# A change to a kernel

A Trainium2 kernel in Tile. Each change is traced through the code before it is run; then its result is given, and at the end why.

## The inputs

The reference program's inputs, by name, type and shape:

~~~text
L0_attn_x: float32 [2, 1024, 512]
L0_attn_Wq: float32 [512, 512]
L0_attn_bq: float32 [512]
L0_attn_Wk: float32 [128, 512]
L0_attn_bk: float32 [128]
L0_attn_Wv: float32 [128, 512]
L0_attn_bv: float32 [128]
L0_attn_Wo: float32 [512, 512]
L0_attn_bo: float32 [512]
L0_ffn_gate_w: float32 [1408, 512]
L0_ffn_up_w: float32 [1408, 512]
L0_ffn_down_w: float32 [512, 1408]
L0_ffn_gate_s: float32 [1408]
L0_ffn_up_s: float32 [1408]
L0_ffn_down_s: float32 [512]
~~~

## The kernel

This version passes the check below.

~~~python
import math
import concourse.bass as bass
import concourse.tile as tile
from concourse import mybir
from concourse.masks import make_identity
F32 = mybir.dt.float32
I32 = mybir.dt.int32
F32R = mybir.dt.float32r
AF = mybir.ActivationFunctionType
ALU = mybir.AluOpType
AX = mybir.AxisListType
PSUM = bass.MemoryType.PSUM
DRAM = bass.MemoryType.DRAM
P = 128
B, T, D = 2, 1024, 512
HQ, HKV, HD = 32, 8, 16
G = HQ // HKV
E = 32
INTER = 1408
NT = T // P
NC = D // P
NF = INTER // P
W = D + 2 * HKV * HD
QK = D + HKV * HD
KV = D + HKV * HD
HALF = 512
NH = T // HALF
TH = HALF // P
SCALE = 1.0 / math.sqrt(HD)
EPS = 1e-5
UNITS = [(b, qh, g) for b in range(B) for qh in range(NH) for g in range(HKV)]
US = NT
STEPS = len(UNITS) * US
QS = HKV * US
RING = 5
PIECES = 3 * NF
LOW = 0xFFF
LEAD = 12
def attn_ffn_kernel(tc, x, wqkv, bqkv, wo, bo, rope, wg, wu, wd, gs, us, ds, out):
    nc = tc.nc
    def pool(name, bufs=1, **kw):
        return tc.alloc_tile_pool(name=name, bufs=bufs, **kw)
    base = pool("base")
    dram = pool("dram", space=DRAM)
    dram2 = pool("dram2", 2, space=DRAM)
    ap1 = pool("ap1")
    ap2 = pool("ap2", 2)
    ap4 = pool("ap4", 4)
    ap3 = pool("ap3", 3)
    wp = pool("wp", RING, side="right")
    qp1 = pool("qp1", side="right")
    qp2 = pool("qp2", 2, side="right")
    qp4 = pool("qp4", 4, side="right")
    sp4 = pool("sp4", 4, side="right")
    ps_q = pool("ps_q", 4, space=PSUM)
    ps_a0 = pool("ps_a0", 4, space=PSUM)
    psf = [(ps_q, "pf")]
    def bank(name, shape=(P, HALF)):
        p, tag = psf[0]
        return p.tile(list(shape), F32, tag=tag, name=name)
    ident = base.tile([P, P], F32, name="ident")
    make_identity(nc, ident)
    wqkv_sb = qp1.tile([P, NC, W], F32, name="wqkv_sb")
    bcol = qp1.tile([P, QK // P], F32, name="bcol")
    bv_sb = qp1.tile([P, W - KV], F32, name="bv_sb")
    rope_sb = qp1.tile([P, NT, 2, HD], F32, name="rope_sb")
    XS = {}
    def load_x(b, t):
        if b == 0:
            if t % TH == 0:
                XS["first"] = ap3.tile([P, TH, D], F32, tag="prob", name="xs0")
            XS[b, t] = XS["first"][:, t % TH, :]
        else:
            XS[b, t] = qp4.tile([P, D], F32, tag="xs", name="xs")
        nc.sync.dma_start(out=XS[b, t], in_=x[b, t * P : (t + 1) * P, :])
    def load_wqkv(n0, n1):
        nc.sync.dma_start(out=wqkv_sb[:, :, n0:n1], in_=wqkv[:, :, n0:n1])
    nc.sync.dma_start(out=rope_sb, in_=rope)
    for t in range(TH):
        load_x(0, t)
    for t in range(TH, NT):
        load_x(0, t)
    load_wqkv(D, KV)
    nc.sync.dma_start(out=bcol, in_=bqkv[:, 0:QK].rearrange("o (m p) -> p (o m)", p=P))
    load_wqkv(0, P)
    load_wqkv(KV, W)
    nc.sync.dma_start(out=bv_sb, in_=bqkv[:, KV:W].to_broadcast([P, W - KV]))
    load_wqkv(P, D)
    wo_sb = base.tile([P, NC, D], F32, name="wo_sb")
    bo_sb = base.tile([P, D], F32, name="bo_sb")
    dsb = base.tile([P, D], F32, name="dsb")
    gst = base.tile([P, NF], F32, name="gst")
    ust = base.tile([P, NF], F32, name="ust")
    gs2 = base.tile([P, NF], F32, name="gs2")
    mhalf = base.tile([P, 1], F32, name="mhalf")
    nc.gpsimd.memset(mhalf, -0.5)
    def load_weights():
        nc.sync.dma_start(out=wo_sb, in_=wo)
        nc.sync.dma_start(out=bo_sb, in_=bo.to_broadcast([P, D]))
        nc.sync.dma_start(out=dsb, in_=ds.to_broadcast([P, D]))
        nc.sync.dma_start(out=gst, in_=gs)
        nc.sync.dma_start(out=ust, in_=us)
        nc.gpsimd.tensor_scalar(gs2, gst, 0.5, None, ALU.mult)
    qT, kT = [], []
    for b in range(B):
        qT_b = dram.tile([NH, 2, 2 * D, HALF], F32, name=f"qT{b}")
        kT_b = dram.tile([2 * HKV * HD, T], F32, name=f"kT{b}")
        qT.append(qT_b)
        kT.append(kT_b)
    x1d = dram.tile([B * T, D], F32, name="x1d")
    vas, mts = [], []
    for b in range(B):
        va = ap1.tile([P, NT, HKV, HD, 2], F32, name=f"va{b}")
        nc.gpsimd.memset(va, 1.0)
        vas.append(va)
    ones = ap1.tile([P, P], F32R, name="ones")
    nc.gpsimd.memset(ones.bitcast(F32), 1.0)
    for i in range(2):
        mt = ap1.tile([P, HALF], F32R, name=f"mt{i}")
        nc.gpsimd.memset(mt.bitcast(F32), 0.0)
        mts.append(mt)
    wsd = dram.tile([PIECES, P, D], F32, name="wsd")
    low = ap1.tile([P, D], I32, name="low")
    flag = base.tile([1, 1], I32, name="flag")
    nc.gpsimd.memset(low, 0)
    SW, SR = {}, {}
    def piece_load(i):
        if i >= PIECES:
            return
        SW[i] = sp4.tile([P, D], F32, tag="sw", name="sw")
        if i < 2 * NF:
            f, up = divmod(i, 2)
            nc.sync.dma_start(
                out=SW[i].rearrange("p (c n) -> p c n", n=P),
                in_=(wu if up else wg)[:, :, f * P : (f + 1) * P],
            )
        else:
            nc.sync.dma_start(out=SW[i], in_=wd[:, i - 2 * NF, :])
    def piece_round(i):
        w = SW.pop(i)
        SR[i] = sp4.tile([P, D], F32R, tag="sr", name="sr")
        nc.scalar.copy(SR[i], w)
        nc.vector.scalar_tensor_tensor(
            low, w.bitcast(I32), LOW, low, ALU.bitwise_and, ALU.bitwise_or
        )
    def piece_store(i):
        nc.sync.dma_start(out=wsd[i], in_=SR.pop(i).bitcast(F32))
    def low_flag():
        red = ap1.tile([P, 1], I32, name="red")
        fl = dram.tile([P, 1], I32, name="fl")
        flr = ap1.tile([1, P], I32, name="flr")
        nc.vector.tensor_reduce(red, low, AX.X, ALU.max)
        nc.sync.dma_start(out=fl, in_=red)
        nc.sync.dma_start(out=flr, in_=fl.rearrange("p o -> o p"))
        after(4, lambda: nc.vector.tensor_reduce(flag, flr, AX.X, ALU.max))
    later = {}
    early = {}
    now = [0]
    def after(n, f):
        later.setdefault(now[0] + n, []).append(f)
    XT, QB = {}, {}
    swap = [(i ^ (HD // 2)) for i in range(E)]
    cosT = qp1.tile([P, T], F32, name="cosT")
    sinT = qp1.tile([P, T], F32, name="sinT")
    def rope_turn():
        rep = qp1.tile([P, NT * 2, P // HD, HD], F32, name="rep")
        nc.vector.tensor_copy(
            rep,
            rope_sb.rearrange("p t s d -> p (t s) d")
            .unsqueeze(2)
            .to_broadcast([P, NT * 2, P // HD, HD]),
        )
        for i, tab in enumerate((cosT, sinT)):
            for half in range(NH):
                pt = bank("pt")
                for t in range(TH):
                    row = rep[:, (half * TH + t) * 2 + i, :, :]
                    nc.tensor.transpose(
                        pt[:, t * P : (t + 1) * P],
                        row.rearrange("p h d -> p (h d)"),
                        ident,
                    )
                nc.scalar.copy(tab[:, half * HALF : (half + 1) * HALF], pt)
    def x_turn(b, t):
        half = t // TH
        if t % TH == 0:
            XT[b, half] = qp2.tile([P, NC, HALF], F32, tag="xT", name="xT")
        xs = XS.pop((b, t))
        pt = bank("pt", (P, NC, P))
        for c in range(NC):
            nc.tensor.transpose(pt[:, c, :], xs[:, c * P : (c + 1) * P], ident)
        to = XT[b, half][:, :, (t % TH) * P : (t % TH + 1) * P]
        if b == 0 and t % 2:
            nc.vector.tensor_copy(to, pt)
        else:
            nc.scalar.copy(to, pt)
    def qk_block(b, half, m, c0=0, c1=NC, fast=False):
        if c0 == 0:
            QB["p"] = bank("pq")
        pq = QB["p"]
        for c in range(c0, c1):
            nc.tensor.matmul(
                pq,
                wqkv_sb[:, c, m * P : (m + 1) * P],
                XT[b, half][:, c, :],
                start=c == 0,
                stop=c == NC - 1,
            )
        if c1 < NC:
            return
        ns = slice(half * HALF, (half + 1) * HALF)
        q = qp2.tile([P, HALF], F32, tag="q", name="q")
        rot = qp1.tile([P, HALF], F32, tag="rot", name="rot")
        t1 = qp1.tile([P, HALF], F32, tag="t1", name="t1")
        hi = qp2.tile([P, HALF], F32R, tag="hi", name="hi")
        lo = qp2.tile([P, HALF], F32R, tag="lo", name="lo")
        nc.scalar.activation(q, pq, AF.Identity, bias=bcol[:, m : m + 1])
        e = nc.vector if fast else nc.gpsimd
        nc.gpsimd.tensor_tensor(t1, q, cosT[:, ns], ALU.mult)
        def rest():
            nc.vector.stream_shuffle(rot, q, swap)
            e.tensor_tensor(rot, rot, sinT[:, ns], ALU.mult)
            e.tensor_tensor(t1, t1, rot, ALU.add)
            (nc.scalar.copy if fast else nc.gpsimd.tensor_copy)(hi, t1)
            e.tensor_tensor(lo, t1, hi.bitcast(F32), ALU.subtract)
        def store():
            for i, h in enumerate((hi, lo)):
                if m == D // P:
                    nc.sync.dma_start(
                        out=kT[b].rearrange("(p r) n -> p r n", r=2)[:, i, ns], in_=h.bitcast(F32)
                    )
                else:
                    nc.sync.dma_start(
                        out=qT[b][half, i, m * 2 * P : (m + 1) * 2 * P, :].rearrange(
                            "(p r) n -> p r n", r=2
                        ),
                        in_=h.bitcast(F32).unsqueeze(1).to_broadcast([P, 2, HALF]),
                    )
        if fast:
            rest()
            store()
        else:
            after(1, rest)
            after(3, store)
    def v_block(b, half):
        pv = bank("pv", (P, TH, HKV * HD))
        for t in range(TH):
            for c in range(NC):
                nc.tensor.matmul(
                    pv[:, t, :],
                    XT[b, half][:, c, t * P : (t + 1) * P],
                    wqkv_sb[:, c, KV:W],
                    start=c == 0,
                    stop=c == NC - 1,
                )
        nc.vector.tensor_tensor(
            vas[b][:, half * TH : (half + 1) * TH, :, :, 0],
            pv.rearrange("p t (g d) -> p t g d", d=HD),
            bv_sb.rearrange("p (g d) -> p g d", d=HD).unsqueeze(1).to_broadcast([P, TH, HKV, HD]),
            ALU.add,
        )
    KS, QH, QL, MX = {}, {}, {}, {}
    def prep(u):
        b, qh, g = UNITS[u]
        KS[u] = ap3.tile([P, T], F32R, tag="KS", name="KS")
        QH[u] = ap3.tile([P, HALF], F32R, tag="QH", name="QH")
        QL[u] = ap3.tile([P, HALF], F32R, tag="QL", name="QL")
        for j in range(G):
            nc.sync.dma_start(
                out=KS[u][j * E : (j + 1) * E, :].bitcast(F32), in_=kT[b][g * E : (g + 1) * E, :]
            )
        for i, op in enumerate((QH[u], QL[u])):
            nc.sync.dma_start(out=op.bitcast(F32), in_=qT[b][qh, i, g * P : (g + 1) * P, :])
    PA, PB = {}, {}
    def max_pass(n, j, i):
        u, s = divmod(n, US)
        t, half = divmod(s, NH)
        if u not in MX:
            MX[u] = ap2.tile([P, TH, G, NH], F32, tag="mx", name="mx")
        r = slice(j * E, (j + 1) * E)
        if i == 0:
            PA[n, j] = ps_a[0].tile([P, HALF], F32, tag="pa", name="pa")
        nc.tensor.matmul(
            PA[n, j],
            (QH, QL)[i][u][r, t * P : (t + 1) * P],
            KS[u][r, half * HALF : (half + 1) * HALF],
            start=i == 0,
            stop=i == 1,
        )
        if i == 1:
            nc.vector.tensor_reduce(MX[u][:, t, j, half : half + 1], PA.pop((n, j)), AX.X, ALU.max)
    def max_rows(u):
        neg = ap2.tile([P, TH, G], F32, tag="neg", name="neg")
        nc.vector.tensor_reduce(neg, MX.pop(u), AX.X, ALU.max, negate=True)
        mm = ap2.tile([P, G, 2, TH], F32R, tag="mm", name="mm")
        hi, lo = (mm[:, :, i, :].rearrange("p j t -> p t j") for i in range(2))
        nc.vector.tensor_copy(hi, neg)
        nc.vector.tensor_tensor(lo, neg, hi.bitcast(F32), ALU.subtract)
        mr = ap2.tile([P, E], F32, tag="mr", name="mr")
        nc.vector.transpose(mr, mm.bitcast(F32).rearrange("p j i t -> p (j i t)"))
        md = dram2.tile([E, P], F32, tag="md", name="md")
        for k in range(P // E):
            nc.sync.dma_start(out=md[:, k * E : (k + 1) * E], in_=mr[k * E : (k + 1) * E, :])
        rows = md.rearrange("(j i t) n -> i j (t n)", j=G, i=2)
        for i in range(2):
            nc.sync.dma_start(out=mts[u % 2][i : P : E, :].bitcast(F32), in_=rows[i])
    def exp_pass(n, j, i, prob, alone=False):
        u, kc = divmod(n, US)
        r = slice(j * E, (j + 1) * E)
        if i == 0:
            pa = alone and (j == G - 1) != (n % 2)
            PB[n, j] = (ps_a[0] if pa else ps_b).tile(
                [P, HALF], F32, tag="pa" if pa else "pb", name="pb"
            )
        nc.tensor.matmul(
            PB[n, j],
            ones[r, :] if i == 2 else KS[u][r, kc * P : (kc + 1) * P],
            (QH[u], QL[u], mts[u % 2])[i][r, :],
            start=i == 0,
            stop=i == 2,
        )
        if i == 2:
            nc.scalar.activation(prob[:, j, :], PB.pop((n, j)), AF.Exp, scale=SCALE)
    PV, PVN, NUM = {}, {}, {}
    def av(n, prob):
        u, kc = divmod(n, US)
        b, qh, g = UNITS[u]
        done = PVN[u] = PVN.get(u, -1) + 1
        if done == 0:
            PV[u] = ps_v.tile([P, HALF], F32, tag="pv", name="pv")
        for j in range(G):
            nc.tensor.matmul(
                PV[u][j * E : (j + 1) * E, :],
                vas[b][:, kc, g, :, :].rearrange("p d o -> p (d o)"),
                prob[:, j, :],
                start=done == 0,
                stop=done == US - 1,
            )
        if done == US - 1:
            unit_out(u)
    def unit_out(u):
        b, qh, g = UNITS[u]
        q = u // HKV
        o = ap1.tile([P, HALF], F32, tag="o", name="o")
        nc.scalar.copy(o, PV.pop(u))
        if g % 2 == 0:
            NUM[q, g // 2] = ap4.tile([P, HALF], F32, tag="num", name="num")
            NUM["den"] = ap1.tile([P, HALF], F32, tag="den", name="den")
        num, den = NUM[q, g // 2], NUM["den"]
        r0 = (g % 2) * G * HD
        rows = slice(r0, r0 + G * HD)
        nc.sync.dma_start(out=num[rows, :], in_=o[0:P:2, :])
        nc.sync.dma_start(out=den[rows, :], in_=o[1:P:2, :])
        if g % 2:
            c = now[0] // 2
            for k in range(TH):
                ns = slice(k * P, (k + 1) * P)
                f = lambda ns=ns: nc.vector.reciprocal(den[:, ns], den[:, ns])
                if g == HKV - 1:
                    after(k // 2 + 1, f)
                else:
                    early.setdefault(c + 2 + k // 2, []).append(f)
            f = lambda: nc.vector.tensor_tensor(num, num, den, ALU.mult)
            if g == HKV - 1:
                after(3, f)
            else:
                early.setdefault(c + 4, []).append(f)
    XQ, FP = {}, {}
    DONE = set()
    LASTQ = B * NH - 1
    def load_residual(q, t):
        b, qh = divmod(q, NH)
        XQ[q, t] = fp5.tile([P, D], F32, tag="xq", name="xq")
        r = qh * TH + t
        nc.sync.dma_start(out=XQ[q, t], in_=x[b, r * P : (r + 1) * P, :])
        nc.gpsimd.tensor_tensor(XQ[q, t], XQ[q, t], bo_sb, ALU.add)
    WT, ASKED = {}, [0]
    def ask_weights(n):
        while ASKED[0] <= min(n, B * NH * 2 * NF - 1):
            i = ASKED[0]
            WT[i] = wp.tile([P, NC, P], F32R, tag="wt", name="wt")
            nc.sync.dma_start(
                out=WT[i].bitcast(F32).rearrange("p c n -> p (c n)"), in_=wsd[i % (2 * NF)]
            )
            ASKED[0] += 1
    def sums(row):
        st = fp2.tile([P, 6], F32, tag="st", name="st")
        mv = fp2.tile([P, 2], F32, tag="mv", name="mv")
        nc.vector.bn_stats(st, row)
        nc.vector.bn_aggr(mv, st)
        rs = fp2.tile([P, 1], F32, tag="rs", name="rs")
        nc.gpsimd.tensor_scalar(rs, mv[:, 1:2], EPS, None, ALU.add)
        nc.gpsimd.tensor_tensor(rs, rs, mhalf, ALU.pow)
        return mv, rs
    def norm(row, e):
        mv, rs = sums(row)
        e.tensor_scalar(row, row, mv[:, 0:1], rs, ALU.subtract, ALU.mult)
    def project(q, t):
        py = bank("py")
        for c in range(NC):
            nc.tensor.matmul(
                py,
                NUM[q, c][:, t * P : (t + 1) * P],
                wo_sb[:, c, :],
                start=c == 0,
                stop=c == NC - 1,
            )
        if q == LASTQ:
            row = XQ[q, t]
            nc.vector.tensor_tensor(row, py, row, ALU.add)
            mv, rs = sums(row)
            after(
                1,
                lambda: nc.vector.tensor_scalar(
                    row, row, mv[:, 0:1], rs, ALU.subtract, ALU.mult
                ),
            )
            return
        nc.vector.tensor_tensor(XQ[q, t], py, XQ[q, t], ALU.add)
        after(1, lambda: norm(XQ[q, t], nc.gpsimd))
    def x1_turn(q, t):
        if t == 0:
            FP["x1"] = [fp1.tile([P, NC, HALF], F32R, tag=f"x1{i}", name=f"x1{i}") for i in "hl"]
        px = bank("px", (P, NC, P))
        for c in range(NC):
            nc.tensor.transpose(px[:, c, :], XQ[q, t][:, c * P : (c + 1) * P], ident)
        hi, lo = (x[:, :, t * P : (t + 1) * P] for x in FP["x1"])
        nc.scalar.copy(hi, px)
        nc.vector.tensor_tensor(lo, px, hi.bitcast(F32), ALU.subtract)
        r = q * TH + t
        nc.sync.dma_start(out=x1d[r * P : (r + 1) * P, :], in_=XQ[q, t])
    def hidden(q, f, up):
        i = (q * NF + f) * 2 + up
        w = WT.pop(i)
        p = bank("pg")
        for c in range(NC):
            for k, x1 in enumerate(FP["x1"]):
                nc.tensor.matmul(
                    p,
                    w[:, c, :],
                    x1[:, c, :],
                    start=c == 0 and k == 0,
                    stop=c == NC - 1 and k == 1,
                )
        ask_weights(i + RING - 1)
        if not up:
            if f == 0:
                FP["h"] = [
                    fp1.tile([P, NF, HALF], F32R, tag=f"h{i}", name=f"h{i}") for i in "hl"
                ]
            th = FP["tmp"].tile([P, HALF], F32, tag="th", name="th")
            z = FP["z"] = FP["tmp"].tile([P, HALF], F32, tag="z", name="z")
            nc.scalar.activation(th, p, AF.Tanh, scale=gs2[:, f : f + 1])
            nc.scalar.mul(z, p, gs2[:, f : f + 1])
            after(
                1, lambda: nc.vector.scalar_tensor_tensor(z, th, 1.0, z, ALU.add, ALU.mult)
            )
            return
        hi, lo = (h[:, f, :] for h in FP["h"])
        z = FP["z"]
        pus = FP["tmp"].tile(
            [P, HALF], F32, tag="pus" if q == LASTQ else "th", name="pus"
        )
        nc.scalar.mul(pus, p, ust[:, f : f + 1])
        def rest():
            nc.gpsimd.tensor_tensor(z, pus, z, ALU.mult)
            if q == LASTQ:
                nc.scalar.copy(hi, z)
                nc.vector.tensor_tensor(lo, z, hi.bitcast(F32), ALU.subtract)
            else:
                nc.gpsimd.tensor_copy(hi, z)
                nc.gpsimd.tensor_tensor(lo, z, hi.bitcast(F32), ALU.subtract)
        after(1, rest)
    def down(q, t, f0=0, f1=NF):
        if f0 == 0:
            FP["d", t] = bank("pd")
        pd = FP["d", t]
        for f in range(f0, f1):
            for k, h in enumerate(FP["h"]):
                nc.tensor.matmul(
                    pd,
                    h[:, f, t * P : (t + 1) * P],
                    wd_sb[:, f, :],
                    start=f == 0 and k == 0,
                    stop=f == NF - 1 and k == 1,
                )
        if f1 < NF:
            return
        ys = fp1.tile([P, D], F32, tag="ys", name="ys")
        if q == LASTQ:
            nc.vector.tensor_tensor(ys, pd, dsb, ALU.mult)
            nc.vector.tensor_tensor(XQ[q, t], ys, XQ[q, t], ALU.add)
            norm(XQ[q, t], nc.vector)
        else:
            nc.scalar.copy(ys, pd)
            nc.gpsimd.tensor_tensor(ys, ys, dsb, ALU.mult)
            nc.gpsimd.tensor_tensor(XQ[q, t], ys, XQ[q, t], ALU.add)
            after(1, lambda: norm(XQ[q, t], nc.gpsimd))
        def store():
            b, qh = divmod(q, NH)
            r = qh * TH + t
            nc.sync.dma_start(out=out[b, r * P : (r + 1) * P, :], in_=XQ.pop((q, t)))
            for i in range(TH):
                if (q + 1, i) not in XQ and q < LASTQ and (q + 1, i) not in DONE:
                    if i <= t + (q + 1 == LASTQ):
                        DONE.add((q + 1, i))
                        load_residual(q + 1, i)
        after(1 if q == LASTQ else 2 if now[0] >= STEPS else 5, store)
    fill = [lambda a=(0, half, m): qk_block(*a) for half, m in ((0, 2), (0, 3))]
    fill += [lambda m=m: qk_block(0, 1, m) for m in range(QK // P - 1)]
    def two_turns(t):
        for i in (t, t + 1):
            x_turn(1, i)
            if i + TH < NT:
                load_x(1, i + TH)
    for half in range(NH):
        fill += [lambda t=half * TH + i: two_turns(t) for i in (0, 2)]
        fill += [lambda a=(1, half, m): qk_block(*a) for m in (QK // P - 1, *range(QK // P - 1))]
        fill.append(lambda half=half: v_block(1, half))
    fill = [(0, f) for f in fill]
    def quarter(q):
        first = (q + 1) * QS // 2 + 3
        fs = [lambda t=t: (project(q, t), project(q, t + 1)) for t in (0, 2)]
        fs += [lambda t=t: (x1_turn(q, t), x1_turn(q, t + 1)) for t in (0, 2)]
        for f in range(NF):
            for up in (0, 1):
                fs.append(lambda a=(q, f, up): hidden(*a))
        downs = [(t, 0, NF) for t in range(TH)]
        if q == LASTQ:
            downs[:2] = [(0, 0, NF - 1), (1, 0, NF - 1), (0, NF - 1, NF), (1, NF - 1, NF)]
        for a in downs:
            fs.append(lambda a=a: down(q, *a))
        return [(first, f) for f in fs]
    PHASES = 4 + 2 * NF + TH
    DOWNS = TH
    order = tc.manual_schedule()
    order.__enter__()
    for t in range(TH):
        x_turn(0, t)
    rope_turn()
    for t in range(TH, NT):
        x_turn(0, t)
    qk_block(0, 0, D // P, fast=True)
    qk_block(0, 1, D // P, fast=True)
    qk_block(0, 0, 0, fast=True)
    for half in range(NH):
        v_block(0, half)
    prep(0)
    prep(1)
    ps_a = [ps_a0]
    for n in range(LEAD):
        now[0] = n - LEAD
        for a in "0a 1a 0b 1b 2a 3a 2b 3b".split():
            max_pass(n, int(a[0]), "ab".index(a[1]))
        for f in later.pop(now[0], ()):
            f()
        if n % US == US - 1:
            max_rows(n // US)
        if n == 2:
            qk_block(0, 0, 1)
        if n == 7:
            prep(2)
    for t in range(4):
        load_x(1, t)
    for p in (ps_a0, ps_q):
        p.release()
    ps_a[0] = pool("ps_a", 4, space=PSUM)
    ps_b = pool("ps_b", 3, space=PSUM)
    ps_v = pool("ps_v", 1, space=PSUM)
    psf[0] = (ps_a[0], "pa")
    load_weights()
    for i in range(4):
        piece_load(i)
    WITH_FILL = """F B2a0 B0a0 A3a1 A1a0 B2b0 B0b0 A3b1 A1b0 B2c0 B0c0 A3a0 B1a1 V0 B1b1 A3b0 A0a0
        B2a1 B1c1 B3a0 A0a1 B2b1 A1a1 B3b0 B2c1 A0b1 A1b1 B3c0 V1 A2a0 A0b0 B1a0 B3a1 A2a1 B0a1 B3b1
        B1b0 A2b0 B0b1 B1c0 B3c1 A2b1 B0c1""".split()
    NO_FILL = """A1a1 A2a0 A1a0 A2b0 B3a0 A1b0 B3b0 B0a0 A1b1 B3c0 B0b0 A3a1 B0c0 V0 B1a0 A0a0 A3b1 B2a1
        B1b0 A0a1 B3a1 B2b1 B1c0 A0b1 B3b1 B2c1 V1 B3c1 B1a1 A0b0 B2a0 B1b1 A3a0 A3b0 B1c1 B2b0 B2c0
        A2a1 A2b1 B0a1 B0b1 B0c1""".split()
    NO_A = """F B0a0 B1a0 B2a0 B3a0 B0b0 B1b0 B2b0 B3b0 B0c0 B1c0 B2c0 B3c0 V0 B0a1 B1a1 B2a1 B3a1 B0b1
        B1b1 B2b1 B3b1 B0c1 B1c1 B2c1 B3c1 V1""".split()
    def v_hook(n):
        now[0] = n
        for f in later.pop(n, ()):
            f()
    before = None
    for c in range(STEPS // 2):
        probs = {}
        pieces = [i for i in (2 * c - 4, 2 * c - 3) if 0 <= i < PIECES]
        for i in pieces:
            piece_round(i)
        if pieces:
            after(1, lambda ps=pieces: [(piece_store(i), piece_load(i + 4)) for i in ps])
        for f in early.pop(c, ()):
            f()
        alone = 2 * c + LEAD >= STEPS
        has_fill = bool(fill) and fill[0][0] <= c
        if c >= (STEPS - QS) // 2:
            has_fill = has_fill and len(fill) > 2
        for s in NO_A if alone else WITH_FILL if has_fill else NO_FILL:
            if s == "F":
                if has_fill:
                    fill.pop(0)[1]()
                    while c < (STEPS - QS) // 2 and (rest := len(fill) % PHASES) and QS // 2 - 1 - c % (QS // 2) < rest < DOWNS:
                        fill.pop(0)[1]()
                continue
            n = 2 * c + int(s[-1])
            if s[0] == "V":
                v_hook(n)
                if before is not None:
                    av(n - 2, before[n - 2])
                continue
            j, i = int(s[1]), "abc".index(s[2])
            if s[0] == "A":
                max_pass(n + LEAD, j, i)
                continue
            if i == 2 and n not in probs:
                probs[n] = ap3.tile([P, G, HALF], F32, tag="prob", name="prob")
            exp_pass(n, j, i, probs.get(n), alone)
        before = probs
        u, s = divmod(2 * c + 1, US)
        if s == US - 1 and u + 3 < len(UNITS):
            prep(u + 3)
        if (2 * c + 1 + LEAD) % US == US - 1 and not alone:
            max_rows((2 * c + 1 + LEAD) // US)
        if c == QS // 2 - 10:
            low_flag()
        if c == QS // 2 - 6:
            sp4.release()
            qp4.release()
            qp2.release()
            qp1.release()
            fp1 = pool("fp1", side="right")
            fp2 = pool("fp2", 2, side="right")
            fp5 = pool("fp5", 5, side="right")
            wd_sb = fp1.tile([P, NF, D], F32R, name="wd_sb")
            nc.sync.dma_start(
                out=wd_sb.bitcast(F32), in_=wsd[2 * NF : PIECES].rearrange("f p n -> p f n")
            )
            FP["tmp"] = fp1
            ask_weights(RING - 1)
            for t in range(TH):
                load_residual(0, t)
            for q in range(B * NH - 1):
                fill.extend(quarter(q))
    for n, prob in sorted(before.items()):
        v_hook(n + 2)
        av(n, prob)
    for p in (ps_v, ps_b, ps_a[0], ap3):
        p.release()
    FP["tmp"] = tp2 = pool("tp2", 2)
    ps_x = pool("ps_x", 8, space=PSUM)
    psf[0] = (ps_x, "px")
    rest = fill[-2:]
    del fill[-2:]
    last = quarter(LASTQ)
    while later:
        v_hook(min(later))
    fill += [rest[0], last[0], rest[1], *last[1:4]]
    n = 2 * STEPS
    def drain():
        nonlocal n
        while fill or later:
            v_hook(n)
            if fill:
                fill.pop(0)[1]()
            n += 1
    drain()
    fill += last[4:]
    drain()
    order.__exit__(None, None, None)
    for p in (ps_x, fp5, fp2, fp1, wp, tp2, ap4, ap2, ap1):
        p.release()
    general = nc.values_load(flag[0:1, 0:1])
    with tc.If(general != 0):
        feed_forward(tc, x1d, wg, wu, wd, gs2, ust, dsb, mhalf, ident, out)
    for p in (dram2, dram, base):
        p.release()
def feed_forward(tc, x1d, wg, wu, wd, gs2, ust, dsb, mhalf, ident, out):
    nc = tc.nc
    one = tc.alloc_tile_pool(name="g_one", bufs=1)
    two = tc.alloc_tile_pool(name="g_two", bufs=2)
    ps = tc.alloc_tile_pool(name="g_ps", bufs=2, space=PSUM)
    wgf = one.tile([P, NC, INTER], F32, name="wgf")
    wuf = one.tile([P, NC, INTER], F32, name="wuf")
    wdf = one.tile([P, NF, D], F32, name="wdf")
    for w, src in ((wgf, wg), (wuf, wu), (wdf, wd)):
        nc.sync.dma_start(out=w, in_=src)
    for q in range(B * NH):
        b, qh = divmod(q, NH)
        rows = one.tile([P, TH, D], F32, tag="rows", name="rows")
        nc.sync.dma_start(
            out=rows, in_=x1d[q * HALF : (q + 1) * HALF, :].rearrange("(t p) d -> p t d", p=P)
        )
        xT = one.tile([P, NC, HALF], F32, tag="xT", name="xT")
        for t in range(TH):
            pt = ps.tile([P, NC, P], F32, tag="pt", name="pt")
            for c in range(NC):
                nc.tensor.transpose(pt[:, c, :], rows[:, t, c * P : (c + 1) * P], ident)
            nc.scalar.copy(xT[:, :, t * P : (t + 1) * P], pt)
        h = one.tile([P, NF, HALF], F32, tag="h", name="h")
        for f in range(NF):
            pgu = []
            for w, tag in ((wgf, "pg"), (wuf, "pu")):
                p = ps.tile([P, HALF], F32, tag=tag, name=tag)
                for c in range(NC):
                    nc.tensor.matmul(
                        p, w[:, c, f * P : (f + 1) * P], xT[:, c, :], start=c == 0, stop=c == NC - 1
                    )
                pgu.append(p)
            th = two.tile([P, HALF], F32, tag="th", name="th")
            z = two.tile([P, HALF], F32, tag="z", name="z")
            nc.scalar.activation(th, pgu[0], AF.Tanh, scale=gs2[:, f : f + 1])
            nc.scalar.mul(z, pgu[0], gs2[:, f : f + 1])
            nc.vector.scalar_tensor_tensor(z, th, 1.0, z, ALU.add, ALU.mult)
            nc.scalar.mul(h[:, f, :], pgu[1], ust[:, f : f + 1])
            nc.gpsimd.tensor_tensor(h[:, f, :], h[:, f, :], z, ALU.mult)
        for t in range(TH):
            pd = ps.tile([P, D], F32, tag="pg", name="pd")
            for f in range(NF):
                nc.tensor.matmul(
                    pd, h[:, f, t * P : (t + 1) * P], wdf[:, f, :], start=f == 0, stop=f == NF - 1
                )
            ys = two.tile([P, D], F32, tag="ys", name="ys")
            nc.vector.tensor_tensor(ys, pd, dsb, ALU.mult)
            nc.vector.tensor_tensor(ys, ys, rows[:, t, :], ALU.add)
            st = two.tile([P, 6], F32, tag="st", name="st")
            mv = two.tile([P, 2], F32, tag="mv", name="mv")
            rs = two.tile([P, 1], F32, tag="rs", name="rs")
            nc.vector.bn_stats(st, ys)
            nc.vector.bn_aggr(mv, st)
            nc.gpsimd.tensor_scalar(rs, mv[:, 1:2], EPS, None, ALU.add)
            nc.gpsimd.tensor_tensor(rs, rs, mhalf, ALU.pow)
            nc.vector.tensor_scalar(ys, ys, mv[:, 0:1], rs, ALU.subtract, ALU.mult)
            r = qh * TH + t
            nc.sync.dma_start(out=out[b, r * P : (r + 1) * P, :], in_=ys)
    for p in (ps, two, one):
        p.release()
def _laid_out(i):
    import numpy as np
    def chunks(w):
        wt = np.asarray(w).T
        return np.ascontiguousarray(wt.reshape(-1, P, wt.shape[1]).transpose(1, 0, 2))
    qkv = [np.asarray(i[f"L0_attn_{k}"]) for k in ("Wq", "Wk", "Wv")]
    bias = [np.asarray(i[f"L0_attn_{k}"]) for k in ("bq", "bk", "bv")]
    inv = (1.0 / np.float32(10000.0) ** (np.arange(0, HD, 2, dtype=np.float32) / np.float32(HD))).astype(
        np.float32
    )
    ang = np.arange(T, dtype=np.float32)[:, None] * inv[None, :]
    cos, sin = np.cos(ang), np.sin(ang)
    rope = np.stack([np.concatenate([cos, cos], 1), np.concatenate([-sin, sin], 1)], 1)
    rope = rope.astype(np.float32).reshape(NT, P, 2, HD).transpose(1, 0, 2, 3)
    return {
        "x": np.asarray(i["L0_attn_x"]),
        "wqkv": chunks(np.concatenate(qkv, 0)),
        "bqkv": np.concatenate(bias)[None, :],
        "wo": chunks(i["L0_attn_Wo"]),
        "bo": np.asarray(i["L0_attn_bo"])[None, :],
        "rope": rope,
        "wg": chunks(i["L0_ffn_gate_w"]),
        "wu": chunks(i["L0_ffn_up_w"]),
        "wd": chunks(i["L0_ffn_down_w"]),
        "gs": np.asarray(i["L0_ffn_gate_s"]).reshape(NF, P).T,
        "us": np.asarray(i["L0_ffn_up_s"]).reshape(NF, P).T,
        "ds": np.asarray(i["L0_ffn_down_s"])[None, :],
    }
def kernel(**inputs):
    import numpy as np
    import concourse.bacc as bacc
    from concourse.bass_utils import run_bass_kernel_spmd
    nc = bacc.Bacc("TRN2", target_bir_lowering=False, num_devices=1)
    arrays, args = {}, []
    for name, a in _laid_out(inputs).items():
        a = np.ascontiguousarray(a)
        arrays[f"in_{name}_dram"] = a
        args.append(
            nc.dram_tensor(f"in_{name}_dram", a.shape, mybir.dt.from_np(a.dtype), kind="ExternalInput").ap()
        )
    args.append(nc.dram_tensor("out_0_dram", (B, T, D), F32, kind="ExternalOutput").ap())
    with tile.TileContext(nc) as tc:
        attn_ffn_kernel(tc, *args)
    r = run_bass_kernel_spmd(nc, [arrays], core_ids=[0])
    return r.results[0]["out_0_dram"]
~~~

## The check

Each version is built for the chip and then run in the instruction-level simulator with its race detector on. The run must end, and the outputs must be finite and agree with the reference within bounds. A version can fail by a data race, a semaphore race, a deadlock, NaN or inf, wrong values, a read of memory that it has not written, or a refusal by the build. The simulator fills memory that was never written with NaN and refuses most reads of bytes that still belong to an earlier tile. Tile gives a tile its slot at its first write; tiles of one tag take their slots in the order in which the code first writes them, while other ready work may be reordered; a deadlock over slots is found when the kernel is built.

## Change 1, to the kernel above

~~~diff
--- before.py
+++ after.py
@@ -52,8 +52,8 @@
     qp2 = pool("qp2", 2, side="right")
     qp4 = pool("qp4", 4, side="right")
     sp4 = pool("sp4", 4, side="right")
+    ps_a0 = pool("ps_a0", 4, space=PSUM)
     ps_q = pool("ps_q", 4, space=PSUM)
-    ps_a0 = pool("ps_a0", 4, space=PSUM)
     psf = [(ps_q, "pf")]
     def bank(name, shape=(P, HALF)):
         p, tag = psf[0]
@@ -78,11 +78,11 @@
     nc.sync.dma_start(out=rope_sb, in_=rope)
     for t in range(TH):
         load_x(0, t)
-    for t in range(TH, NT):
-        load_x(0, t)
     load_wqkv(D, KV)
     nc.sync.dma_start(out=bcol, in_=bqkv[:, 0:QK].rearrange("o (m p) -> p (o m)", p=P))
     load_wqkv(0, P)
+    for t in range(TH, NT):
+        load_x(0, t)
     load_wqkv(KV, W)
     nc.sync.dma_start(out=bv_sb, in_=bqkv[:, KV:W].to_broadcast([P, W - KV]))
     load_wqkv(P, D)
@@ -163,24 +163,19 @@
     cosT = qp1.tile([P, T], F32, name="cosT")
     sinT = qp1.tile([P, T], F32, name="sinT")
     def rope_turn():
-        rep = qp1.tile([P, NT * 2, P // HD, HD], F32, name="rep")
-        nc.vector.tensor_copy(
-            rep,
-            rope_sb.rearrange("p t s d -> p (t s) d")
-            .unsqueeze(2)
-            .to_broadcast([P, NT * 2, P // HD, HD]),
-        )
+        tabs = qp1.tile([2 * HD, T], F32, name="tabs")
+        for half in range(NH):
+            pt = ps_a0.tile([P, HALF], F32, tag="pa", name="pt")
+            for t in range(TH):
+                rows = rope_sb[:, half * TH + t, :, :].rearrange("p s d -> p (s d)")
+                nc.tensor.transpose(pt[0 : 2 * HD, t * P : (t + 1) * P], rows, ident)
+            to = tabs[:, half * HALF : (half + 1) * HALF]
+            (nc.vector.tensor_copy if half else nc.scalar.copy)(to, pt[0 : 2 * HD, :])
         for i, tab in enumerate((cosT, sinT)):
-            for half in range(NH):
-                pt = bank("pt")
-                for t in range(TH):
-                    row = rep[:, (half * TH + t) * 2 + i, :, :]
-                    nc.tensor.transpose(
-                        pt[:, t * P : (t + 1) * P],
-                        row.rearrange("p h d -> p (h d)"),
-                        ident,
-                    )
-                nc.scalar.copy(tab[:, half * HALF : (half + 1) * HALF], pt)
+            nc.sync.dma_start(
+                out=tab.rearrange("(g d) n -> g d n", d=HD),
+                in_=tabs[i * HD : (i + 1) * HD, :].unsqueeze(0).to_broadcast([P // HD, HD, T]),
+            )
     def x_turn(b, t):
         half = t // TH
         if t % TH == 0:
@@ -190,39 +185,46 @@
         for c in range(NC):
             nc.tensor.transpose(pt[:, c, :], xs[:, c * P : (c + 1) * P], ident)
         to = XT[b, half][:, :, (t % TH) * P : (t % TH + 1) * P]
-        if b == 0 and t % 2:
+        if b == 0 and t < TH and t % 2:
             nc.vector.tensor_copy(to, pt)
         else:
             nc.scalar.copy(to, pt)
-    def qk_block(b, half, m, c0=0, c1=NC, fast=False):
+    def qk_block(b, half, m, c0=0, c1=NC, t0=0, t1=TH, way="pool", direct=None):
         if c0 == 0:
             QB["p"] = bank("pq")
-        pq = QB["p"]
+        w = (t1 - t0) * P
+        pq = QB["p"][:, 0:w]
         for c in range(c0, c1):
             nc.tensor.matmul(
                 pq,
                 wqkv_sb[:, c, m * P : (m + 1) * P],
-                XT[b, half][:, c, :],
+                XT[b, half][:, c, t0 * P : t1 * P],
                 start=c == 0,
                 stop=c == NC - 1,
             )
         if c1 < NC:
             return
-        ns = slice(half * HALF, (half + 1) * HALF)
-        q = qp2.tile([P, HALF], F32, tag="q", name="q")
-        rot = qp1.tile([P, HALF], F32, tag="rot", name="rot")
-        t1 = qp1.tile([P, HALF], F32, tag="t1", name="t1")
-        hi = qp2.tile([P, HALF], F32R, tag="hi", name="hi")
-        lo = qp2.tile([P, HALF], F32R, tag="lo", name="lo")
+        n0 = half * HALF + t0 * P
+        ns = slice(n0, n0 + w)
+        q = qp2.tile([P, HALF], F32, tag="q", name="q")[:, 0:w]
+        rot = qp2.tile([P, HALF], F32, tag="rot", name="rot")[:, 0:w]
+        t1_ = qp2.tile([P, HALF], F32, tag="t1", name="t1")[:, 0:w]
+        hi = qp2.tile([P, HALF], F32R, tag="hi", name="hi")[:, 0:w]
+        lo = qp2.tile([P, HALF], F32R, tag="lo", name="lo")[:, 0:w]
         nc.scalar.activation(q, pq, AF.Identity, bias=bcol[:, m : m + 1])
-        e = nc.vector if fast else nc.gpsimd
-        nc.gpsimd.tensor_tensor(t1, q, cosT[:, ns], ALU.mult)
-        def rest():
+        e = nc.vector if way == "fast" else nc.gpsimd
+        nc.gpsimd.tensor_tensor(t1_, q, cosT[:, ns], ALU.mult)
+        def rotate():
             nc.vector.stream_shuffle(rot, q, swap)
             e.tensor_tensor(rot, rot, sinT[:, ns], ALU.mult)
-            e.tensor_tensor(t1, t1, rot, ALU.add)
-            (nc.scalar.copy if fast else nc.gpsimd.tensor_copy)(hi, t1)
-            e.tensor_tensor(lo, t1, hi.bitcast(F32), ALU.subtract)
+            e.tensor_tensor(t1_, t1_, rot, ALU.add)
+            (nc.gpsimd.tensor_copy if way == "pool" else nc.scalar.copy)(hi, t1_)
+            if direct:
+                direct(0, hi)
+        def low_half():
+            e.tensor_tensor(lo, t1_, hi.bitcast(F32), ALU.subtract)
+            if direct:
+                direct(1, lo)
         def store():
             for i, h in enumerate((hi, lo)):
                 if m == D // P:
@@ -231,20 +233,21 @@
                     )
                 else:
                     nc.sync.dma_start(
-                        out=qT[b][half, i, m * 2 * P : (m + 1) * 2 * P, :].rearrange(
+                        out=qT[b][half, i, m * 2 * P : (m + 1) * 2 * P, t0 * P : t1 * P].rearrange(
                             "(p r) n -> p r n", r=2
                         ),
-                        in_=h.bitcast(F32).unsqueeze(1).to_broadcast([P, 2, HALF]),
+                        in_=h.bitcast(F32).unsqueeze(1).to_broadcast([P, 2, w]),
                     )
-        if fast:
-            rest()
-            store()
-        else:
-            after(1, rest)
-            after(3, store)
-    def v_block(b, half):
-        pv = bank("pv", (P, TH, HKV * HD))
-        for t in range(TH):
+        if way == "fast":
+            return rotate, low_half, store
+        after(1, rotate)
+        after(1, low_half)
+        after(3, store)
+    def v_block(b, half, t0=0, t1=TH):
+        if t0 == 0:
+            QB["v"] = bank("pv", (P, TH, HKV * HD))
+        pv = QB["v"]
+        for t in range(t0, t1):
             for c in range(NC):
                 nc.tensor.matmul(
                     pv[:, t, :],
@@ -253,6 +256,8 @@
                     start=c == 0,
                     stop=c == NC - 1,
                 )
+        if t1 < TH:
+            return
         nc.vector.tensor_tensor(
             vas[b][:, half * TH : (half + 1) * TH, :, :, 0],
             pv.rearrange("p t (g d) -> p t g d", d=HD),
@@ -260,26 +265,48 @@
             ALU.add,
         )
     KS, QH, QL, MX = {}, {}, {}, {}
-    def prep(u):
-        b, qh, g = UNITS[u]
+    def operands(u):
         KS[u] = ap3.tile([P, T], F32R, tag="KS", name="KS")
         QH[u] = ap3.tile([P, HALF], F32R, tag="QH", name="QH")
         QL[u] = ap3.tile([P, HALF], F32R, tag="QL", name="QL")
+    def prep(u):
+        b, qh, g = UNITS[u]
+        operands(u)
         for j in range(G):
             nc.sync.dma_start(
                 out=KS[u][j * E : (j + 1) * E, :].bitcast(F32), in_=kT[b][g * E : (g + 1) * E, :]
             )
         for i, op in enumerate((QH[u], QL[u])):
             nc.sync.dma_start(out=op.bitcast(F32), in_=qT[b][qh, i, g * P : (g + 1) * P, :])
+    def first_k(half):
+        def f(i, h):
+            for j in range(G):
+                nc.sync.dma_start(
+                    out=KS[0][j * E + i : (j + 1) * E : 2, half * HALF : (half + 1) * HALF].bitcast(F32),
+                    in_=h[0:HD, :].bitcast(F32),
+                )
+        return f
+    def first_q(t0, t1):
+        def f(i, h):
+            for r in range(2):
+                nc.sync.dma_start(
+                    out=(QH, QL)[i][0][r:P:2, t0 * P : t1 * P].bitcast(F32),
+                    in_=h[0 : G * HD, :].bitcast(F32),
+                )
+        return f
     PA, PB = {}, {}
+    def a_bank(k):
+        k %= sum(len_ for _, len_ in ps_a)
+        p = ps_a[0][0] if k < ps_a[0][1] else ps_a[1][0]
+        return p.tile([P, HALF], F32, tag="pa", name="pa")
     def max_pass(n, j, i):
         u, s = divmod(n, US)
-        t, half = divmod(s, NH)
+        half, t = divmod(s, TH)
         if u not in MX:
             MX[u] = ap2.tile([P, TH, G, NH], F32, tag="mx", name="mx")
         r = slice(j * E, (j + 1) * E)
         if i == 0:
-            PA[n, j] = ps_a[0].tile([P, HALF], F32, tag="pa", name="pa")
+            PA[n, j] = a_bank(n * G + j)
         nc.tensor.matmul(
             PA[n, j],
             (QH, QL)[i][u][r, t * P : (t + 1) * P],
@@ -309,7 +336,7 @@
         r = slice(j * E, (j + 1) * E)
         if i == 0:
             pa = alone and (j == G - 1) != (n % 2)
-            PB[n, j] = (ps_a[0] if pa else ps_b).tile(
+            PB[n, j] = (ps_a[0][0] if pa else ps_b).tile(
                 [P, HALF], F32, tag="pa" if pa else "pb", name="pb"
             )
         nc.tensor.matmul(
@@ -506,8 +533,7 @@
                         DONE.add((q + 1, i))
                         load_residual(q + 1, i)
         after(1 if q == LASTQ else 2 if now[0] >= STEPS else 5, store)
-    fill = [lambda a=(0, half, m): qk_block(*a) for half, m in ((0, 2), (0, 3))]
-    fill += [lambda m=m: qk_block(0, 1, m) for m in range(QK // P - 1)]
+    fill = [lambda m=m: qk_block(0, 1, m) for m in range(QK // P - 1)]
     def two_turns(t):
         for i in (t, t + 1):
             x_turn(1, i)
@@ -535,39 +561,59 @@
     DOWNS = TH
     order = tc.manual_schedule()
     order.__enter__()
+    rope_turn()
     for t in range(TH):
         x_turn(0, t)
-    rope_turn()
+    operands(0)
+    ka, kb, kc = qk_block(0, 0, D // P, way="fast", direct=first_k(0))
+    qa, qb, qc = qk_block(0, 0, 0, t0=0, t1=2, way="fast", direct=first_q(0, 2))
+    ka()
+    qa()
+    kb()
+    qb()
+    qd, qe, qf = qk_block(0, 0, 0, t0=2, t1=TH, way="fast", direct=first_q(2, TH))
+    qd()
+    qe()
+    kc()
+    qc()
+    qf()
     for t in range(TH, NT):
         x_turn(0, t)
-    qk_block(0, 0, D // P, fast=True)
-    qk_block(0, 1, D // P, fast=True)
-    qk_block(0, 0, 0, fast=True)
-    for half in range(NH):
-        v_block(0, half)
-    prep(0)
-    prep(1)
-    ps_a = [ps_a0]
+    ps_q.release()
+    ps_a1 = pool("ps_a1", 2, space=PSUM)
+    ps_q = pool("ps_q", 2, space=PSUM)
+    psf[0] = (ps_q, "pf")
+    ps_a = [(ps_a0, 4), (ps_a1, 2)]
+    now[0] = -LEAD
+    beside = [lambda c=c: qk_block(0, 1, D // P, c, c + 2, way="act", direct=first_k(1)) for c in (0, 2)]
+    beside += [lambda c=c: qk_block(0, 0, 1, c, c + 2, way="act") for c in (0, 2)]
+    beside += [lambda a=(0, 0, t): v_block(*a, a[2] + 2) for t in (0, 2)]
+    beside += [lambda c=c: qk_block(0, 0, 2, c, c + 2, way="act") for c in (0, 2)]
+    beside += [lambda a=(0, 1, t): v_block(*a, a[2] + 2) for t in (0, 2)]
+    beside += [lambda c=c: qk_block(0, 0, 3, c, c + 2, way="act") for c in (0, 2)]
+    beside.pop(0)()
     for n in range(LEAD):
         now[0] = n - LEAD
-        for a in "0a 1a 0b 1b 2a 3a 2b 3b".split():
+        for a in "0a 1a 2a 3a 0b 1b 2b 3b".split():
             max_pass(n, int(a[0]), "ab".index(a[1]))
+        if beside:
+            beside.pop(0)()
         for f in later.pop(now[0], ()):
             f()
         if n % US == US - 1:
             max_rows(n // US)
-        if n == 2:
-            qk_block(0, 0, 1)
-        if n == 7:
+        if n == 5:
+            prep(1)
+        if n == 9:
             prep(2)
     for t in range(4):
         load_x(1, t)
-    for p in (ps_a0, ps_q):
+    for p in (ps_q, ps_a1, ps_a0):
         p.release()
-    ps_a[0] = pool("ps_a", 4, space=PSUM)
+    ps_a[:] = [(pool("ps_a", 4, space=PSUM), 4)]
     ps_b = pool("ps_b", 3, space=PSUM)
     ps_v = pool("ps_v", 1, space=PSUM)
-    psf[0] = (ps_a[0], "pa")
+    psf[0] = (ps_a[0][0], "pa")
     load_weights()
     for i in range(4):
         piece_load(i)
@@ -646,7 +692,7 @@
     for n, prob in sorted(before.items()):
         v_hook(n + 2)
         av(n, prob)
-    for p in (ps_v, ps_b, ps_a[0], ap3):
+    for p in (ps_v, ps_b, ps_a[0][0], ap3):
         p.release()
     FP["tmp"] = tp2 = pool("tp2", 2)
     ps_x = pool("ps_x", 8, space=PSUM)
~~~

### Trace

1. Hunks in order.
 - PSUM pools: `ps_a0` is now allocated before `ps_q`.
 - Loads: the second half of x moves after `load_wqkv(0, P)`.
 - `rope_turn`: `rep` becomes `tabs` [32, T]; two `ps_a0` banks are used, then two DMAs fill `cosT` and `sinT`.
 - `x_turn`: a different copy engine for some t.
 - `qk_block`: column ranges, `rot` and `t1` move to `qp2` (2 slots), and the fast way returns three closures.
 - `v_block`: split over t. `operands`, `first_k`, `first_q`: direct SBUF-to-SBUF fills of unit 0.
 - `max_pass`: half-major order and `a_bank` over 6 banks.
 - Fill list: two blocks removed. Prologue: new call order, `ps_q` cut to 2 banks plus `ps_a1` of 2, and a `beside` list. Pool releases and `ps_a` become tuples.

2. PSUM stack. `ps_a0`(4) and `ps_q`(4) make 8 banks. `ps_q.release()`, then `ps_a1`(2) and `ps_q`(2), again make 8. The release `(ps_q, ps_a1, ps_a0)` is last-in-first-out. Then 4 + 3 + 1 = 8. Every later use reads `ps_a[0][0]`, so nothing is left as a bare pool.

3. SBUF space. `rep` took 16·8·16·4 = 8192 B per partition. `tabs` takes 1024·4 = 4096 B, and the second slots of `rot` and `t1` add 2·2048 = 4096 B. The net change is zero bytes.

4. `rope_turn` data. `rope_sb[:, t, :, :]` has 32 columns; its transpose fills 32 partitions of `pt` with cos in rows 0–15 and sin in 16–31. `tabs[i * HD : (i + 1) * HD, :]` selects the right table. Both halves are written before the DMAs read. The DMA destination is `tab.rearrange("(g d) n -> g d n", d=HD)`: its leading dim steps 16 partitions and its second dim steps one partition. The source has a broadcast in front and its partitions in dim 1. The Trainium skill's DMA rules say that an SBUF-side pattern whose non-leading dim steps whole partitions builds and runs but mis-addresses on the chip. Whether the simulator models this, or the library rewrites the pattern, is not shown. This remains an open risk, not a certainty.

5. Direct fills. `kT` row is 2p + i. `first_k` writes rows `j * E + i : (j + 1) * E : 2` from `h[0:HD]`, so row 2p + i of each of 4 groups matches. `first_q` writes r = 0 and 1 from `h[0 : G * HD]`, 64 rows onto 128, matching `(p r)`. Columns 0–255 and 256–511 are covered by the two q parts. All of QH[0] and QL[0], and KS[0] half 0, are written before n = 0.

6. KS[0] half 1. `beside.pop(0)()` does c 0–2 at now = -12; n = 0 does c 2–4 and registers `after(1, rotate)` at -11, run in n = 1. `max_pass` for n = 0..3 has half = 0, and half 1 starts at n = 4. The writes are traced three trips ahead, so the dependency is recorded. The max columns `[t, j, half]` are all filled by n = 7, when `max_rows(0)` runs.

7. `beside` trips. There are 12 entries, one taken before the loop, 11 at n = 0..10. Each bank opened in `QB["p"]` is finished by the next trip, since pairs are adjacent. Blocks end at n = 0 (k half 1), 2 (m = 1), 6 (m = 2), 10 (m = 3), with stores at n = 3, 5, 9 and now = 1. `prep(1)` at n = 5 needs both kT halves (prologue and n = 3) and q block 0 (prologue). `prep(2)` at n = 9 needs m = 1, stored at n = 5. The removed fill entries m = 2, 3 are covered here.

8. Slots in the `beside` part: does a `hi` write come before the store that frees its slot? At n = 3 the list for now = -9 holds the first block's store, then the second's rotate, so the store comes first. That order is sound.

9. The same question for the prologue. Call the tiles k (#1), q 0–2 (#2) and q 2–4 (#3). `hi` and `lo` come from `qp2`, two slots each.
 - `ka()` writes hi#1; `qa()` writes hi#2; both slots are taken.
 - `kb()` and `qb()` write lo#1 and lo#2; both slots are taken.
 - Third block: q#3 and t1#3 replace #1, whose last readers (the shuffle in `ka`, the subtract in `kb`) are already traced. Those two are fine, and so is rot#3.
 - `qd()` writes hi#3 through `nc.scalar.copy`. It needs hi#1 or hi#2 released.
 - hi#1 is still read by `kc()` (its `store` loops over `(hi, lo)`), and hi#2 by `qc()`. Both calls come after `qd()` and `qe()`.

10. Following that through. The calls run `qd()`, `qe()`, `kc()`, `qc()`, `qf()`. `qd` also issues `direct(0, hi)` on the sync queue, reading hi#3. In code order this DMA stands before `kc`'s stores on the same sync queue. It waits for hi#3's write; that write waits for hi#1's release; the release waits for `kc`'s stores, queued behind the waiting DMA. This is a closed cycle. `qe` repeats it for lo#3.

11. Could reordering open it? `kc`'s stores depend only on hi#1 and lo#1, so a scheduler free to pull ready work forward could issue them first and free the slot. This region is inside `order = tc.manual_schedule()`, whose name says the written order is kept; its body is not printed. The old fast path ran `rest()` and `store()` together, so it never needed three live `hi` tiles. With the written order kept, the build finds the cycle.

12. `a_bank`: n = 0 takes 4 banks of `ps_a0`; n = 1 takes 2 of `ps_a1`, then 2 of `ps_a0`. At most 4 are open at once, each released by its reduce. Nothing blocks there.

13. Weighing. The slot cycle on `hi` in the prologue is met at build time and is certain if written order holds. The mis-addressed rope replication would come later, at run time, if modelled at all. The main doubt is whether ready stores may overtake. The forecast is a deadlock over the `hi` slots, found by the build.

Verdict before the run: it deadlocks (chance of passing: 36 in 100).

### Result

The version deadlocked.

~~~text
DeadlockException: Deadlock detected!
Tile hi_249 (needed by I-256, InstTensorCopy from kernel.py::221) is waiting for a slot of tag 'hi' (without tag= or offset=, a tile's tag is its name) of pool 'qp2' (bufs=2); all of that tag's slots are held by hi_203, hi_215.
If the tiles on a line above must be live at the same time, raise bufs= for their tag or give some of them another tag.
  line 826, in kernel: with tile.TileContext(nc) as tc:
~~~

## Trying a fix

Steps 9 and 10 found this fault. `hi_249`, the third block's, is needed by I-256, the copy in `qd()`; `hi_203` (k) and `hi_215` (first q part) hold both slots of `qp2`. `kc()` must come before `qd()`, and it frees `lo` for `qe()` too.

~~~diff
--- before.py
+++ after.py
@@ -573,7 +573,7 @@
     qb()
     qd, qe, qf = qk_block(0, 0, 0, t0=2, t1=TH, way="fast", direct=first_q(2, TH))
+    kc()
     qd()
     qe()
-    kc()
     qc()
     qf()
~~~

With `kc()` ahead of `qd()`, the last reads of the first `hi` and `lo` are written before the third tiles need a slot. `qc()` then frees the second pair before the `beside` blocks rotate, so two slots suffice and no space is added. The remaining risk is the rope replication of step 4, whose patterns carry partitions in the second dim and which the deadlock hid. It may give wrong values, but a pass is more likely. Chance of passing: 70 in 100.

The patched version was refused by the build.

~~~text
AssertionError: AP partition dimension must have nonzero step
  line 826, in kernel: with tile.TileContext(nc) as tc:
~~~

### A second try, on top of the first

The first fault is gone: the slot deadlock no longer shows, and a fault it hid does. The build now refuses an access pattern whose partition dimension has step zero. The message names no operand, only line 826 in `kernel`. The likely one is in `rope_turn`: `tabs[i * HD : (i + 1) * HD, :].unsqueeze(0).to_broadcast([P // HD, HD, T])` puts a broadcast of 8 with step 0 in front, so dim 0 of an SBUF source repeats and its 16 partitions stand in dim 1. Change 1 brought that line in. The destination `(g d) n -> g d n` also steps partitions in dim 1, which step 4 doubted. A repair can copy 16 rows to each of 8 groups with partitions in dim 0 on both sides, so one plain DMA per group is used. The broadcast in `store` is `unsqueeze(1)`, behind the partitions, and stays.

~~~diff
--- before.py
+++ after.py
@@ -173,8 +173,9 @@
             (nc.vector.tensor_copy if half else nc.scalar.copy)(to, pt[0 : 2 * HD, :])
         for i, tab in enumerate((cosT, sinT)):
-            nc.sync.dma_start(
-                out=tab.rearrange("(g d) n -> g d n", d=HD),
-                in_=tabs[i * HD : (i + 1) * HD, :].unsqueeze(0).to_broadcast([P // HD, HD, T]),
-            )
+            for g in range(P // HD):
+                nc.sync.dma_start(
+                    out=tab[g * HD : (g + 1) * HD, :],
+                    in_=tabs[i * HD : (i + 1) * HD, :],
+                )
     def x_turn(b, t):
         half = t // TH
~~~

Each of the 16 copies has 16 partitions in dim 0 and 1024 contiguous columns on both sides, so no partition step is zero and both the source and the destination are addressed plainly. The eight groups cover all 128 partitions of `cosT` and of `sinT`. No tile or slot is added. The remaining risk is another refusal or a wrong value that neither earlier run reached; the traced slots and columns speak against it. Chance of passing: 83 in 100.

The patched version passed the check.

The pass bears out both repairs together; the patched version was not run on a chip. `kc()` first cures the slot cycle, and the 16 plain copies cure the refused pattern. The one broadcast DMA per table is given up. The first try's "must come before `qd()`" is too strong: `qc()` there would also free a slot of each tag. The second try inferred the operand; no run tests the destination pattern alone.

## Why change 1 failed

The rule comes from the message: a tile waits for a slot of its tag. It waits for the last reader of an earlier tile, and here those readers are the stores. That they were not moved ahead fits `tc.manual_schedule()`, whose body is not printed.

In the kernel before the change, `rest()` and `store()` ran together in each fast block, so the stores of two blocks stood before the third `hi` write.

The second fault has its own rule, given by the build: the partition dimension of an access pattern must have a nonzero step. Before the change nothing in `rope_turn` broke it. `rep` was filled through `.unsqueeze(2)`, with the repeat behind the partitions, and the transposes turned the repeated columns into partitions.

On a chip. The build stops while the instructions are being ordered, so no program exists and nothing reaches a chip.

The trace in hindsight. The forecast was right. Steps 9 and 10 decided it. Step 10 closes the cycle through the sync queue; the message stops earlier, at the copy into the third `hi`. Step 11 rested on the unprinted body of `tc.manual_schedule()`, and the result settles that doubt for this build: the stores did not overtake.

Step 4 looked at the right DMA and saw the broadcast in front of the source, but weighed only partitions in a later dim. Step 13 was wrong to place the fault of that DMA at run time alone. With the deadlock gone, the build refused a zero partition step. Since the patched version replaces the source and destination patterns together, the runs leave open what the destination pattern would have done by itself.

To carry over. When a block's stores are split off and called later under a manual schedule, count, at the first write of each tile, the earlier tiles of its tag whose last use is still to be written. If those last uses stand behind work that waits for the new tile, as `kc`'s stores did on the sync queue, that count must be below `bufs`. When a copy between SBUF tiles repeats rows over partitions, check that dim 0 of both patterns steps partitions and does not repeat.
